# A change to a kernel

A Trainium2 kernel in Tile for eight cores. Each change is traced through the code before it is run; then its result is given, and at the end why.

## The reference

~~~python
import numpy as np
import jax
import jax.numpy as jnp
def _softmax(x, axis=-1):
    return jax.nn.softmax(x, axis=axis)
def _gelu(x):
    return jax.nn.gelu(x, approximate=True)
def _silu(x):
    return jax.nn.silu(x)
def _sigmoid(x):
    return jax.nn.sigmoid(x)
def _layernorm(x, axis=-1, eps=1e-05):
    m = jnp.mean(x, axis=axis, keepdims=True)
    v = jnp.var(x, axis=axis, keepdims=True)
    return (x - m) / jnp.sqrt(v + eps)
def _scatter_add(tgt, idx, src, axis=0):
    return tgt.at[idx].add(src)
def _segment_sum(src, seg, n):
    return jax.ops.segment_sum(src, seg, n)
kernel_name = 'mk_adj_preln_d1_adj_r2_d2340b'
def setup_float32(seed: int=0):
    np.random.seed(seed)
    _w = jnp.asarray
    def _rec_inputs():
        import jax
        import jax.numpy as jnp
        _gk = jax.random.key(0)
        x = -0.0005207 + 1.001 * jax.random.normal(jax.random.fold_in(_gk, 1), (8192, 128), jnp.float32)
        _a = jax.random.bernoulli(jax.random.fold_in(_gk, 2), 0.000244141, (8192, 8192))
        _a = jnp.logical_or(_a, jnp.swapaxes(_a, -1, -2))
        _a = jnp.logical_or(_a, jnp.eye(8192, dtype=bool))
        _af = _a.astype(jnp.float32)
        _af = _af * jax.random.uniform(jax.random.fold_in(_gk, 3), (8192, 8192), jnp.float32, 0.05, 1)
        adj = _af
        return (x, adj)
    x, adj = _rec_inputs()
    def _L0_gnn_setup():
        import jax, jax.numpy as jnp
        import numpy as np
        N = 4096
        D_IN = 128
        D_OUT = 128
        key = jax.random.key(0)
        k1, k2, k3 = jax.random.split(key, 3)
        x = jax.random.normal(k1, (N, D_IN), dtype=jnp.float32)
        adj = jax.random.uniform(k2, (N, N), dtype=jnp.float32)
        W = jax.random.normal(k3, (D_OUT, D_IN), dtype=jnp.float32) * (1.0 / np.sqrt(D_IN))
        return {'x': x, 'adj': adj, 'W': W}
    _L0_gnn_all = _L0_gnn_setup()
    _L0_gnn_in = {k: v for k, v in _L0_gnn_all.items() if k in ('W',)}
    del _L0_gnn_all
    return {'x': x, 'adj': adj, 'L0_gnn_W': _L0_gnn_in['W']}
def reference_float32(x, adj, L0_gnn_W):
    import jax
    import jax.numpy as jnp
    def _L0_gnn_ref(x, adj, W):
        import jax, jax.numpy as jnp
        import numpy as np
        N = 4096
        D_IN = 128
        D_OUT = 128
        A_hat = adj + jnp.eye(adj.shape[0], dtype=adj.dtype)
        d_inv_sqrt = jnp.sum(A_hat, axis=1) ** (-0.5)
        A_norm = d_inv_sqrt[:, None] * A_hat * d_inv_sqrt[None, :]
        support = x @ W.T
        out = A_norm @ support
        return jax.nn.relu(out)
    h = jnp.maximum(_layernorm(x, axis=-1), 0.0)
    x = x + _L0_gnn_ref(h, adj, L0_gnn_W)
    return x
_drawn_inputs = setup_float32
def setup_float32(seed=0):
    import zlib
    import numpy as np
    out = dict(_drawn_inputs(seed))
    spreads = {}
    factors = {}
    for name, (base, spread) in spreads.items():
        noise = np.random.default_rng([zlib.crc32(name.encode()), seed]).standard_normal(out[name].shape)
        drawn = base * np.exp(spread * noise) if base else spread * noise
        out[name] = jnp.asarray(drawn.astype(out[name].dtype))
    for name, factor in factors.items():
        out[name] = (out[name] * factor).astype(out[name].dtype)
    return out
def setup_inputs():
    return {k: jnp.asarray(v).astype(jnp.bfloat16) for k, v in setup_float32(0).items()}
def reference(**inputs):
    out = reference_float32(**{k: v.astype(jnp.float32) for k, v in inputs.items()})
    return jax.tree.map(lambda v: v.astype(jnp.bfloat16), out)
~~~

## The kernel

This version passes the check below.

~~~python
import concourse.bass as bass
from concourse import mybir
from concourse.masks import make_identity
F32 = mybir.dt.float32
BF = mybir.dt.bfloat16
U32 = mybir.dt.uint32
ACTF = mybir.ActivationFunctionType
ALU = mybir.AluOpType
ENG = mybir.EngineType
N = 8192
D = 128
R = 8
ROWS = N // R
NT = ROWS // 32
CA = 1600
EPS = 1e-5
UNITS = [2] * 15 + [1, 1]
LAG = 2
def input_shard_spec():
    s = ("core_a", "core_b", "hbm")
    return {"x": (s, None), "adj": (s, None)}
def kernel(tc, ins, outs):
    nc = tc.nc
    x, adj, w = ins["x"], ins["adj"], ins["L0_gnn_W"]
    out = outs[0]
    ne = len(UNITS)
    starts = [sum(UNITS[:e]) for e in range(ne)]
    unit_of = [e for e in range(ne) for _ in range(UNITS[e])]
    with (
        tc.sbuf_pool(name="big", bufs=1) as big,
        tc.psum_pool(name="ps", bufs=1) as ps,
        tc.psum_pool(name="ps2", bufs=2) as ps2,
    ):
        at = big.tile([128, NT, ROWS], U32, name="at")
        h_all = big.tile([128, NT, 2, D], BF, name="h_all")
        xin = big.tile([128, 8, 2048], BF, name="xin")
        gath = xin[:, 0:4, :].rearrange("p t x -> p (t x)").rearrange("p (r f z) -> p r f z", r=R, f=2)
        d_in = [big.tile([128, UNITS[e], 2], F32, name=f"d_in{e}") for e in range(ne)]
        d_out = [big.tile([16, UNITS[e], 2], F32, name=f"d_out{e}") for e in range(ne)]
        d_sq = [big.tile([16, UNITS[e], 2], F32, name=f"d_sq{e}") for e in range(ne)]
        ident = big.tile([128, 128], F32, name="ident")
        identb = big.tile([128, 128], BF, name="identb")
        sel = big.tile([128, 32], F32, name="sel")
        zero = big.tile([128, 512], BF, name="zero")
        xs = big.tile([128, 16, D], BF, name="xs")
        hs = big.tile([128, 16, D], BF, name="hs")
        st = big.tile([128, 16, 6], F32, name="st")
        mv = big.tile([128, 16, 2], F32, name="mv")
        rs = big.tile([128, 16], F32, name="rs")
        nb = big.tile([128, 16], F32, name="nb")
        wsb = big.tile([128, D], BF, name="wsb")
        wt = big.tile([128, D], BF, name="wt")
        pa = big.tile([128, NT], F32, name="pa")
        pd = big.tile([128, NT], F32, name="pd")
        junk_a = big.tile([128, CA], BF, name="junk_a")
        junk_d = big.tile([128, (2048 - CA) // 2], BF, name="junk_d")
        d32 = big.tile([32, 32], F32, name="d32")
        d_nat = big.tile([128, 2, 4], F32, name="d_nat")
        dh_nat = big.tile([128, 8, D], BF, name="dh_nat")
        oT = big.tile([128, ROWS], BF, name="oT")
        yv = big.tile([128, 2, 512], F32, name="yv")
        o_sb = big.tile([128, 2, 512], BF, name="o_sb")
        acc = [ps.tile([128, 512], F32, name=f"acc{k}") for k in range(2)]
        with (
            tc.collective(
                replica_groups=[list(range(R))],
                shared_outs=[h_all[:], gath] + [t[:] for t in d_in],
                sems=ne + 3,
            ) as cc,
            tc.manual_schedule(),
        ):
            make_identity(nc, ident[:])
            xp = x.rearrange("(g c a e) d -> g a c (e d)", g=8, c=4, a=16)
            for g in range(8):
                nc.gpsimd.dma_start(
                    xs[16 * g : 16 * g + 16, 0:8, :].rearrange("a (c e) d -> a c (e d)", e=2), xp[g]
                )
            for f in range(2):
                nc.scalar.dma_start(
                    xs[:, 8 + 4 * f : 12 + 4 * f, :],
                    x[512 * f : 512 * f + 512].rearrange("(p u) d -> p u d", u=4),
                )
            nc.scalar.dma_start(wsb[:], w[:, :])
            nc.vector.memset(zero[:], 0.0)
            x_units = {}
            def load(u):
                xt = xin[:, 2 * (u % 4) : 2 * (u % 4) + 2, :]
                for q in range(4):
                    nc.sync.dma_start(
                        xt[32 * q : 32 * q + 32],
                        adj[64 * u : 64 * u + 64, 2048 * q : 2048 * q + 2048].rearrange(
                            "(t b) x -> b t x", b=32
                        ),
                    )
                x_units[u] = xt
            def group(t):
                xt = x_units[t // 2]
                v = xt[:, t % 2, :]
                nc.vector.transpose(
                    out=at[:, :, 32 * t : 32 * t + 32],
                    in_=v.bitcast(U32).rearrange("p (s c a) -> p c s a", s=2, a=16),
                )
                n = (2048 - CA) // 2
                nc.scalar.activation(
                    out=junk_a[:], in_=v[:, 0:CA], func=ACTF.Copy, accum_out=pa[:, t : t + 1]
                )
                nc.vector.scalar_tensor_tensor(
                    out=junk_d[:],
                    in0=v[:, CA : CA + n],
                    scalar=1.0,
                    in1=v[:, CA + n : 2048],
                    op0=ALU.mult,
                    op1=ALU.add,
                    accum_out=pd[:, t : t + 1],
                )
            def layernorm(lo):
                for k in range(lo, lo + 8):
                    nc.vector.bn_stats(out=st[:, k, :], in_=xs[:, k, :])
                for k in range(lo, lo + 8):
                    nc.vector.bn_aggr(out=mv[:, k, :], in_=st[:, k, :])
                s = slice(lo, lo + 8)
                nc.vector.tensor_scalar(
                    out=rs[:, s], in0=mv[:, s, 1], scalar1=EPS, scalar2=None, op0=ALU.add
                )
                nc.scalar.activation(out=rs[:, s], in_=rs[:, s], func=ACTF.Sqrt)
                nc.vector.reciprocal(out=rs[:, s], in_=rs[:, s])
                nc.vector.scalar_tensor_tensor(
                    out=nb[:, s], in0=mv[:, s, 0], scalar=-1.0, in1=rs[:, s], op0=ALU.mult, op1=ALU.mult
                )
                for k in range(lo, lo + 8):
                    nc.gpsimd.tensor_scalar(
                        out=hs[:, k, :],
                        in0=xs[:, k, :],
                        scalar1=rs[:, k : k + 1],
                        scalar2=nb[:, k : k + 1],
                        op0=ALU.mult,
                        op1=ALU.add,
                    )
                nc.vector.tensor_scalar(
                    out=hs[:, s, :], in0=hs[:, s, :], scalar1=0.0, scalar2=None, op0=ALU.max
                )
            rowsum_ps = {}
            def combine(e):
                p = ps2.tile([16, UNITS[e], 2], F32, name="comb")
                s = slice(starts[e], starts[e] + UNITS[e])
                for par in range(2):
                    for k, part in enumerate((pa, pd)):
                        nc.tensor.matmul(
                            p[:, :, par], lhsT=sel[:, par::2], rhs=part[:, s], start=k == 0, stop=k == 1
                        )
                rowsum_ps[e] = p
            def invsqrt(e):
                nc.scalar.activation(out=d_sq[e][:], in_=rowsum_ps[e][:], func=ACTF.Sqrt, bias=1.0)
                nc.vector.reciprocal(out=d_out[e][:], in_=d_sq[e][:])
            def send_d(e):
                inc = cc.remote_dma_broadcast_einops(
                    d_in[e][:].rearrange("p t e -> p (t e)"),
                    d_out[e][:].rearrange("p t e -> p (t e)"),
                    remote_sem=cc.sems[e],
                    repeat="R a f -> S (R a) f",
                )
                cc.wait_inc(cc.sems[e], inc, acquire=[d_in[e][:]])
            def scale(e):
                s, n = starts[e], UNITS[e]
                if e >= ne - 2:
                    for k in range(n):
                        for par in range(2):
                            hv = h_all[:, s + k, par, :]
                            nc.vector.tensor_scalar(
                                out=hv, in0=hv, scalar1=d_in[e][:, k, par : par + 1], scalar2=None, op0=ALU.mult
                            )
                else:
                    hv = h_all[:, s : s + n].rearrange("p t e d -> p (t e) d")
                    dv = d_in[e][:].rearrange("p t e -> p (t e)").unsqueeze(2)
                    nc.gpsimd.tensor_tensor(
                        out=hv, in0=hv, in1=dv.to_broadcast([128, 2 * n, D]), op=ALU.mult
                    )
            atb = at[:].rearrange("p c i -> p (c i)").bitcast(BF).rearrange("p (c i e) -> p c e i", c=NT, e=2)
            def mm(c, par, i0, i1, stop=False):
                while i0 < i1:
                    bank = i0 // 512
                    hi = min(i1, 512 * bank + 512)
                    nc.tensor.matmul(
                        acc[bank][:, i0 - 512 * bank : hi - 512 * bank],
                        lhsT=h_all[:, c, par, :],
                        rhs=atb[:, c, par, i0:hi],
                        start=False,
                        stop=stop,
                        skip_group_check=True,
                    )
                    i0 = hi
            done = [[False] * ne for _ in range(ne)]
            def main(je, ie, i_bank=None, stop=False):
                blocks = [b for b in range(ie + 1) if not done[je][b]]
                if not blocks:
                    return
                runs = []
                for b in blocks:
                    lo, hi = 32 * starts[b], 32 * (starts[b] + UNITS[b])
                    if runs and runs[-1][1] == lo:
                        runs[-1][1] = hi
                    else:
                        runs.append([lo, hi])
                    done[je][b] = True
                for k in range(UNITS[je]):
                    for par in range(2):
                        for lo, hi in runs:
                            mm(starts[je] + k, par, lo, hi)
            for u in range(4):
                load(u)
            nc.gpsimd.tensor_copy(identb[:], ident[:])
            nc.gpsimd.tensor_add(sel[:], ident[:, 0:32], ident[:, 32:64])
            nc.gpsimd.tensor_add(sel[:], sel[:], ident[:, 64:96])
            nc.gpsimd.tensor_add(sel[:], sel[:], ident[:, 96:128])
            wps = ps2.tile([128, D], BF, name="wps")
            nc.tensor.transpose(wps[:], wsb[:], identb[:])
            for k in range(2):
                nc.tensor.matmul(acc[k][:], lhsT=zero[:, 0:128], rhs=zero[:], start=True, stop=False, skip_group_check=True)
            pending = None
            for t in range(NT):
                e = unit_of[t]
                group(t)
                if t % 2 == 1 and t // 2 + 4 < NT // 2:
                    load(t // 2 + 4)
                if t == 0:
                    nc.vector.tensor_copy(wt[:], wps[:])
                if t == 1:
                    layernorm(0)
                    inc = cc.remote_dma_broadcast_einops(
                        h_all[:].rearrange("p c e d -> p (c e d)"),
                        hs[:, 0:8, :].rearrange("p k d -> p (k d)"),
                        remote_sem=cc.sems[ne],
                        repeat="R (g a) f -> S (R a) (g f)",
                        sizes={"g": 8, "a": 16},
                    )
                    cc.wait_inc(cc.sems[ne], inc, acquire=[h_all[:]])
                if t == 8:
                    layernorm(8)
                if pending is not None:
                    invsqrt(pending)
                    send_d(pending)
                    if pending - 1 >= 0:
                        scale(pending - 1)
                    pending = None
                if t == starts[e] + UNITS[e] - 1:
                    combine(e)
                    last = e == ne - 1
                    if last:
                        invsqrt(e)
                        send_d(e)
                    else:
                        pending = e
                    if e >= LAG:
                        main(e - LAG, e)
                        if e % 2 == 1 or last:
                            for je in range(e - LAG):
                                main(je, e)
            dps = ps2.tile([32, 32], F32, name="comb")
            nc.tensor.matmul(dps[:], lhsT=pa[:], rhs=sel[:], start=True, stop=False)
            nc.tensor.matmul(dps[:], lhsT=pd[:], rhs=sel[:], start=False, stop=True)
            nc.scalar.activation(out=d32[:], in_=dps[:], func=ACTF.Sqrt, bias=1.0)
            nc.vector.reciprocal(out=d32[:], in_=d32[:])
            for f in range(2):
                nc.scalar.dma_start(
                    d_nat[:, f, :], d32[16 * f : 16 * f + 16, :]
                )
            scale(ne - 2)
            main(ne - 2, ne - 1)
            nc.gpsimd.tensor_tensor(
                out=dh_nat[:],
                in0=hs[:, 8:16, :],
                in1=d_nat[:].rearrange("p f u -> p (f u)").unsqueeze(2).to_broadcast([128, 8, D]),
                op=ALU.mult,
            )
            for f in range(2):
                for u in range(4):
                    nc.tensor.matmul(
                        acc[f][:, u::4],
                        lhsT=dh_nat[:, 4 * f + u, :],
                        rhs=identb[:],
                        start=False,
                        stop=False,
                        skip_group_check=True,
                    )
            scale(ne - 1)
            for f in range(2):
                k0 = starts[ne - 1]
                for k in range(UNITS[ne - 1]):
                    for par in range(2):
                        mm(k0 + k, par, 512 * f, 512 * f + 512, stop=(k == UNITS[ne - 1] - 1 and par == 1))
                if f == 0:
                    nc.scalar.copy(out=oT[:, 0:512], in_=acc[0][:])
                else:
                    nc.vector.tensor_copy(oT[:, 512:1024], acc[1][:])
            for f in range(2):
                y = ps.tile([128, 4, D], F32, name=f"y{f}")
                for u in range(4):
                    nc.tensor.matmul(
                        y[:, u, :], lhsT=oT[:, 512 * f + u : 512 * f + 512 : 4], rhs=wt[:], start=u == 0, stop=u == 3,
                        skip_group_check=True,
                    )
                yf = yv[:, f, :].rearrange("p (u d) -> p u d", u=4)
                nc.vector.tensor_tensor(
                    out=yf, in0=y[:], in1=d_nat[:, f, :].unsqueeze(2).to_broadcast([128, 4, D]), op=ALU.mult
                )
                nc.vector.scalar_tensor_tensor(
                    out=o_sb[:, f, :],
                    in0=yv[:, f, :],
                    scalar=0.0,
                    in1=xs[:, 8 + 4 * f : 12 + 4 * f, :].rearrange("p u d -> p (u d)"),
                    op0=ALU.max,
                    op1=ALU.add,
                )
                inc = cc.remote_dma_broadcast_einops(
                    gath[:, :, f, :],
                    o_sb[:, f, :],
                    remote_sem=cc.sems[ne + 1 + f],
                    repeat="R p f -> S p R f",
                )
                cc.wait_inc(cc.sems[ne + 1 + f], inc, acquire=[gath[:, :, f, :]])
            for f in range(2):
                nc.sync.dma_start(
                    out.rearrange("(r f p u) d -> f p r (u d)", r=R, f=2, u=4)[f], gath[:, :, f, :]
                )
~~~

## The check

Each version is built for the chip and then run in the instruction-level simulator with its race detector on. The run must end, and the outputs must be finite and agree with the reference within bounds. A version can fail by a data race, a semaphore race, a deadlock, NaN or inf, wrong values, a read of memory that it has not written, or a refusal by the build. The simulator fills memory that was never written with NaN and refuses most reads of bytes that still belong to an earlier tile. Tile gives a tile its slot at its first write; tiles of one tag take their slots in the order in which the code first writes them, while other ready work may be reordered; a deadlock over slots is found when the kernel is built.

## Change 1, to the kernel above

~~~diff
--- before.py
+++ after.py
@@ -12,9 +12,9 @@
 R = 8
 ROWS = N // R
 NT = ROWS // 32
-CA = 1600
+CA = 1664
 EPS = 1e-5
-UNITS = [2] * 15 + [1, 1]
+UNITS = [4, 4] + [2] * 11 + [1, 1]
 LAG = 2
 def input_shard_spec():
     s = ("core_a", "core_b", "hbm")
@@ -33,8 +33,8 @@
     ):
         at = big.tile([128, NT, ROWS], U32, name="at")
         h_all = big.tile([128, NT, 2, D], BF, name="h_all")
-        xin = big.tile([128, 8, 2048], BF, name="xin")
-        gath = xin[:, 0:4, :].rearrange("p t x -> p (t x)").rearrange("p (r f z) -> p r f z", r=R, f=2)
+        xin = [big.tile([128, 4, 2048], BF, name=f"xin{k}") for k in range(2)]
+        gath = xin[1][:].rearrange("p t x -> p (t x)").rearrange("p (r f z) -> p r f z", r=R, f=2)
         d_in = [big.tile([128, UNITS[e], 2], F32, name=f"d_in{e}") for e in range(ne)]
         d_out = [big.tile([16, UNITS[e], 2], F32, name=f"d_out{e}") for e in range(ne)]
         d_sq = [big.tile([16, UNITS[e], 2], F32, name=f"d_sq{e}") for e in range(ne)]
@@ -42,24 +42,27 @@
         identb = big.tile([128, 128], BF, name="identb")
         sel = big.tile([128, 32], F32, name="sel")
         zero = big.tile([128, 512], BF, name="zero")
-        xs = big.tile([128, 16, D], BF, name="xs")
-        hs = big.tile([128, 16, D], BF, name="hs")
-        st = big.tile([128, 16, 6], F32, name="st")
-        mv = big.tile([128, 16, 2], F32, name="mv")
-        rs = big.tile([128, 16], F32, name="rs")
-        nb = big.tile([128, 16], F32, name="nb")
+        xp = big.tile([128, 8, D], BF, name="xp")
+        xn = big.tile([128, 2, 4 * D], BF, name="xn")
+        hs = big.tile([128, 8, D], BF, name="hs")
+        st = big.tile([128, 8, 6], F32, name="st")
+        mv = big.tile([128, 8, 2], F32, name="mv")
+        rs = big.tile([128, 8], F32, name="rs")
+        nb = big.tile([128, 8], F32, name="nb")
+        hT = big.tile([128, ROWS], BF, name="hT")
+        hw = big.tile([128, 8, D], BF, name="hw")
         wsb = big.tile([128, D], BF, name="wsb")
         wt = big.tile([128, D], BF, name="wt")
         pa = big.tile([128, NT], F32, name="pa")
         pd = big.tile([128, NT], F32, name="pd")
         junk_a = big.tile([128, CA], BF, name="junk_a")
-        junk_d = big.tile([128, (2048 - CA) // 2], BF, name="junk_d")
-        d32 = big.tile([32, 32], F32, name="d32")
+        junk_d = big.tile([128, 1024], BF, name="junk_d")
+        d32 = big.tile([16, 2, 32], F32, name="d32")
         d_nat = big.tile([128, 2, 4], F32, name="d_nat")
-        dh_nat = big.tile([128, 8, D], BF, name="dh_nat")
         oT = big.tile([128, ROWS], BF, name="oT")
         yv = big.tile([128, 2, 512], F32, name="yv")
         o_sb = big.tile([128, 2, 512], BF, name="o_sb")
+        y = [ps.tile([128, 4, D], F32, name=f"y{k}") for k in range(2)]
         acc = [ps.tile([128, 512], F32, name=f"acc{k}") for k in range(2)]
         with (
             tc.collective(
@@ -70,75 +73,70 @@
             tc.manual_schedule(),
         ):
             make_identity(nc, ident[:])
-            xp = x.rearrange("(g c a e) d -> g a c (e d)", g=8, c=4, a=16)
-            for g in range(8):
-                nc.gpsimd.dma_start(
-                    xs[16 * g : 16 * g + 16, 0:8, :].rearrange("a (c e) d -> a c (e d)", e=2), xp[g]
-                )
-            for f in range(2):
-                nc.scalar.dma_start(
-                    xs[:, 8 + 4 * f : 12 + 4 * f, :],
-                    x[512 * f : 512 * f + 512].rearrange("(p u) d -> p u d", u=4),
-                )
+            xv = x.rearrange("(g c a e) d -> c g a (e d)", g=8, c=4, a=16)
+            for c in range(4):
+                nc.scalar.dma_start(xp[:, 2 * c : 2 * c + 2, :].rearrange("p e d -> p (e d)"), xv[c])
             nc.scalar.dma_start(wsb[:], w[:, :])
             nc.vector.memset(zero[:], 0.0)
-            x_units = {}
-            def load(u):
-                xt = xin[:, 2 * (u % 4) : 2 * (u % 4) + 2, :]
+            def slots(t, n):
+                if t >= NT - 2:
+                    return xin[0][:, t - NT + 2 : t - NT + 2 + n, :]
+                return xin[(t // 4) % 2][:, t % 4 : t % 4 + n, :]
+            def slot(t):
+                return slots(t, 1)[:, 0, :]
+            def load(t0, n):
+                xt = slots(t0, n)
                 for q in range(4):
                     nc.sync.dma_start(
                         xt[32 * q : 32 * q + 32],
-                        adj[64 * u : 64 * u + 64, 2048 * q : 2048 * q + 2048].rearrange(
+                        adj[32 * t0 : 32 * t0 + 32 * n, 2048 * q : 2048 * q + 2048].rearrange(
                             "(t b) x -> b t x", b=32
                         ),
                     )
-                x_units[u] = xt
-            def group(t):
-                xt = x_units[t // 2]
-                v = xt[:, t % 2, :]
-                nc.vector.transpose(
-                    out=at[:, :, 32 * t : 32 * t + 32],
-                    in_=v.bitcast(U32).rearrange("p (s c a) -> p c s a", s=2, a=16),
-                )
-                n = (2048 - CA) // 2
+            def sums(t, ca):
+                v = slot(t)
+                n = (2048 - ca) // 2
                 nc.scalar.activation(
-                    out=junk_a[:], in_=v[:, 0:CA], func=ACTF.Copy, accum_out=pa[:, t : t + 1]
+                    out=junk_a[:, 0:ca], in_=v[:, 0:ca], func=ACTF.Copy, accum_out=pa[:, t : t + 1]
                 )
                 nc.vector.scalar_tensor_tensor(
-                    out=junk_d[:],
-                    in0=v[:, CA : CA + n],
+                    out=junk_d[:, 0:n],
+                    in0=v[:, ca : ca + n],
                     scalar=1.0,
-                    in1=v[:, CA + n : 2048],
+                    in1=v[:, ca + n : 2048],
                     op0=ALU.mult,
                     op1=ALU.add,
                     accum_out=pd[:, t : t + 1],
                 )
-            def layernorm(lo):
-                for k in range(lo, lo + 8):
-                    nc.vector.bn_stats(out=st[:, k, :], in_=xs[:, k, :])
-                for k in range(lo, lo + 8):
+            def flip(t):
+                nc.vector.transpose(
+                    out=at[:, :, 32 * t : 32 * t + 32],
+                    in_=slot(t).bitcast(U32).rearrange("p (s c a) -> p c s a", s=2, a=16),
+                )
+            def layernorm():
+                for k in range(8):
+                    nc.vector.bn_stats(out=st[:, k, :], in_=xp[:, k, :])
+                for k in range(8):
                     nc.vector.bn_aggr(out=mv[:, k, :], in_=st[:, k, :])
-                s = slice(lo, lo + 8)
                 nc.vector.tensor_scalar(
-                    out=rs[:, s], in0=mv[:, s, 1], scalar1=EPS, scalar2=None, op0=ALU.add
-                )
-                nc.scalar.activation(out=rs[:, s], in_=rs[:, s], func=ACTF.Sqrt)
-                nc.vector.reciprocal(out=rs[:, s], in_=rs[:, s])
+                    out=rs[:], in0=mv[:, :, 1], scalar1=EPS, scalar2=None, op0=ALU.add
+                )
+                nc.scalar.activation(out=rs[:], in_=rs[:], func=ACTF.Sqrt)
+                nc.vector.reciprocal(out=rs[:], in_=rs[:])
                 nc.vector.scalar_tensor_tensor(
-                    out=nb[:, s], in0=mv[:, s, 0], scalar=-1.0, in1=rs[:, s], op0=ALU.mult, op1=ALU.mult
-                )
-                for k in range(lo, lo + 8):
-                    nc.gpsimd.tensor_scalar(
+                    out=nb[:], in0=mv[:, :, 0], scalar=-1.0, in1=rs[:], op0=ALU.mult, op1=ALU.mult
+                )
+                for k in range(8):
+                    eng = nc.gpsimd if k < 2 else nc.vector
+                    eng.tensor_scalar(
                         out=hs[:, k, :],
-                        in0=xs[:, k, :],
+                        in0=xp[:, k, :],
                         scalar1=rs[:, k : k + 1],
                         scalar2=nb[:, k : k + 1],
                         op0=ALU.mult,
                         op1=ALU.add,
                     )
-                nc.vector.tensor_scalar(
-                    out=hs[:, s, :], in0=hs[:, s, :], scalar1=0.0, scalar2=None, op0=ALU.max
-                )
+                nc.vector.tensor_scalar(out=hs[:], in0=hs[:], scalar1=0.0, scalar2=None, op0=ALU.max)
             rowsum_ps = {}
             def combine(e):
                 p = ps2.tile([16, UNITS[e], 2], F32, name="comb")
@@ -206,116 +204,142 @@
                     for par in range(2):
                         for lo, hi in runs:
                             mm(starts[je] + k, par, lo, hi)
-            for u in range(4):
-                load(u)
+            def own_degrees(f, eng):
+                dps = ps2.tile([16, 32], F32, name="comb")
+                s = slice(16 * f, 16 * f + 16)
+                nc.tensor.matmul(dps[:], lhsT=pa[:, s], rhs=sel[:], start=True, stop=False)
+                nc.tensor.matmul(dps[:], lhsT=pd[:, s], rhs=sel[:], start=False, stop=True)
+                nc.scalar.activation(out=d32[:, f, :], in_=dps[:], func=ACTF.Sqrt, bias=1.0)
+                nc.vector.reciprocal(out=d32[:, f, :], in_=d32[:, f, :])
+                eng.dma_start(d_nat[:, f, :], d32[:, f, :])
+            def self_term(f):
+                hv = hw[:, 4 * f : 4 * f + 4, :]
+                nc.gpsimd.tensor_tensor(
+                    out=hv, in0=hv, in1=d_nat[:, f, :].unsqueeze(2).to_broadcast([128, 4, D]), op=ALU.mult
+                )
+                nc.tensor.matmul(
+                    y[f][:], lhsT=identb[:], rhs=hv, start=True, stop=False, skip_group_check=True
+                )
+            nc.scalar.activation(out=rs[0:1, 0:1], in_=zero[0:1, 0:1], func=ACTF.Sqrt)
+            load(0, 1)
+            load(1, 1)
+            for t in (2, 4, 6):
+                load(t, 2)
             nc.gpsimd.tensor_copy(identb[:], ident[:])
             nc.gpsimd.tensor_add(sel[:], ident[:, 0:32], ident[:, 32:64])
             nc.gpsimd.tensor_add(sel[:], sel[:], ident[:, 64:96])
             nc.gpsimd.tensor_add(sel[:], sel[:], ident[:, 96:128])
-            wps = ps2.tile([128, D], BF, name="wps")
-            nc.tensor.transpose(wps[:], wsb[:], identb[:])
+            tp = ps.tile([128, 8, 128], BF, name="tp")
+            nc.tensor.transpose(tp[:, 0, :], wsb[:], identb[:])
             for k in range(2):
                 nc.tensor.matmul(acc[k][:], lhsT=zero[:, 0:128], rhs=zero[:], start=True, stop=False, skip_group_check=True)
+            layernorm()
+            nc.vector.tensor_copy(wt[:], tp[:, 0, :])
+            inc = cc.remote_dma_broadcast_einops(
+                h_all[:].rearrange("p c e d -> p (c e d)"),
+                hs[:].rearrange("p k d -> p (k d)"),
+                remote_sem=cc.sems[ne],
+                repeat="R (g a) f -> S (R a) (g f)",
+                sizes={"g": 8, "a": 16},
+            )
+            cc.wait_inc(cc.sems[ne], inc, acquire=[h_all[:]])
+            for k in range(8):
+                nc.tensor.transpose(tp[:, k, :], hs[:, k, :], identb[:])
             pending = None
             for t in range(NT):
                 e = unit_of[t]
-                group(t)
-                if t % 2 == 1 and t // 2 + 4 < NT // 2:
-                    load(t // 2 + 4)
-                if t == 0:
-                    nc.vector.tensor_copy(wt[:], wps[:])
-                if t == 1:
-                    layernorm(0)
-                    inc = cc.remote_dma_broadcast_einops(
-                        h_all[:].rearrange("p c e d -> p (c e d)"),
-                        hs[:, 0:8, :].rearrange("p k d -> p (k d)"),
-                        remote_sem=cc.sems[ne],
-                        repeat="R (g a) f -> S (R a) (g f)",
-                        sizes={"g": 8, "a": 16},
-                    )
-                    cc.wait_inc(cc.sems[ne], inc, acquire=[h_all[:]])
-                if t == 8:
-                    layernorm(8)
+                if t < NT - 1:
+                    sums(t, CA)
+                    flip(t)
+                else:
+                    sums(t, 1024)
+                if t == 3:
+                    hv = hT[:].rearrange("p (g c a z) -> p c g a z", g=8, c=4, a=16)
+                    for c in range(4):
+                        nc.scalar.copy(
+                            out=hv[:, c], in_=tp[:, 2 * c : 2 * c + 2, :].rearrange("p z (g a) -> p g a z", g=8)
+                        )
+                    for f in range(2):
+                        for u in range(4):
+                            nc.tensor.matmul(
+                                y[f][:, u, :],
+                                lhsT=hT[:, 512 * f + u : 512 * f + 512 : 4],
+                                rhs=wt[:],
+                                start=u == 0,
+                                stop=u == 3,
+                                skip_group_check=True,
+                            )
+                        nc.scalar.copy(out=hw[:, 4 * f : 4 * f + 4, :], in_=y[f][:])
+                if t % 2 == 1 and t + 8 < NT - 1:
+                    load(t + 7, 2)
+                if t == 25:
+                    load(30, 1)
+                    load(31, 1)
                 if pending is not None:
                     invsqrt(pending)
                     send_d(pending)
                     if pending - 1 >= 0:
                         scale(pending - 1)
                     pending = None
+                if t == 18:
+                    own_degrees(0, nc.gpsimd)
+                if t == 22:
+                    self_term(0)
+                if t == NT - 2:
+                    for f in range(2):
+                        nc.sync.dma_start(
+                            xn[:, f, :], x[512 * f : 512 * f + 512].rearrange("(p u) d -> p (u d)", u=4)
+                        )
                 if t == starts[e] + UNITS[e] - 1:
                     combine(e)
                     last = e == ne - 1
                     if last:
                         invsqrt(e)
                         send_d(e)
+                        own_degrees(1, nc.sync)
+                        flip(t)
                     else:
                         pending = e
                     if e >= LAG:
-                        main(e - LAG, e)
-                        if e % 2 == 1 or last:
-                            for je in range(e - LAG):
-                                main(je, e)
-            dps = ps2.tile([32, 32], F32, name="comb")
-            nc.tensor.matmul(dps[:], lhsT=pa[:], rhs=sel[:], start=True, stop=False)
-            nc.tensor.matmul(dps[:], lhsT=pd[:], rhs=sel[:], start=False, stop=True)
-            nc.scalar.activation(out=d32[:], in_=dps[:], func=ACTF.Sqrt, bias=1.0)
-            nc.vector.reciprocal(out=d32[:], in_=d32[:])
-            for f in range(2):
-                nc.scalar.dma_start(
-                    d_nat[:, f, :], d32[16 * f : 16 * f + 16, :]
-                )
+                        for je in range(e - LAG, -1, -1):
+                            main(je, e)
             scale(ne - 2)
             main(ne - 2, ne - 1)
-            nc.gpsimd.tensor_tensor(
-                out=dh_nat[:],
-                in0=hs[:, 8:16, :],
-                in1=d_nat[:].rearrange("p f u -> p (f u)").unsqueeze(2).to_broadcast([128, 8, D]),
-                op=ALU.mult,
-            )
-            for f in range(2):
-                for u in range(4):
-                    nc.tensor.matmul(
-                        acc[f][:, u::4],
-                        lhsT=dh_nat[:, 4 * f + u, :],
-                        rhs=identb[:],
-                        start=False,
-                        stop=False,
-                        skip_group_check=True,
-                    )
+            self_term(1)
             scale(ne - 1)
             for f in range(2):
                 k0 = starts[ne - 1]
                 for k in range(UNITS[ne - 1]):
                     for par in range(2):
                         mm(k0 + k, par, 512 * f, 512 * f + 512, stop=(k == UNITS[ne - 1] - 1 and par == 1))
-                if f == 0:
-                    nc.scalar.copy(out=oT[:, 0:512], in_=acc[0][:])
-                else:
-                    nc.vector.tensor_copy(oT[:, 512:1024], acc[1][:])
             for f in range(2):
-                y = ps.tile([128, 4, D], F32, name=f"y{f}")
+                o = 512 * f
+                nc.scalar.copy(out=oT[:, o : o + 256], in_=acc[f][:, 0:256])
+                nc.vector.tensor_copy(oT[:, o + 256 : o + 512], acc[f][:, 256:512])
                 for u in range(4):
                     nc.tensor.matmul(
-                        y[:, u, :], lhsT=oT[:, 512 * f + u : 512 * f + 512 : 4], rhs=wt[:], start=u == 0, stop=u == 3,
+                        y[f][:, u, :], lhsT=oT[:, o + u : o + 512 : 4], rhs=wt[:], start=False, stop=u == 3,
                         skip_group_check=True,
                     )
-                yf = yv[:, f, :].rearrange("p (u d) -> p u d", u=4)
-                nc.vector.tensor_tensor(
-                    out=yf, in0=y[:], in1=d_nat[:, f, :].unsqueeze(2).to_broadcast([128, 4, D]), op=ALU.mult
-                )
-                nc.vector.scalar_tensor_tensor(
-                    out=o_sb[:, f, :],
-                    in0=yv[:, f, :],
-                    scalar=0.0,
-                    in1=xs[:, 8 + 4 * f : 12 + 4 * f, :].rearrange("p u d -> p (u d)"),
-                    op0=ALU.max,
-                    op1=ALU.add,
-                )
+                if f == 0:
+                    for u in range(4):
+                        nc.scalar.activation(
+                            out=yv[:, f, 128 * u : 128 * u + 128], in_=y[f][:, u, :], func=ACTF.Relu,
+                            scale=d_nat[:, f, u : u + 1],
+                        )
+                    nc.vector.tensor_tensor(out=o_sb[:, f, :], in0=yv[:, f, :], in1=xn[:, f, :], op=ALU.add)
+                else:
+                    nc.vector.tensor_tensor(
+                        out=yv[:, f, :].rearrange("p (u d) -> p u d", u=4),
+                        in0=y[f][:],
+                        in1=d_nat[:, f, :].unsqueeze(2).to_broadcast([128, 4, D]),
+                        op=ALU.mult,
+                    )
+                    nc.vector.scalar_tensor_tensor(
+                        out=o_sb[:, f, :], in0=yv[:, f, :], scalar=0.0, in1=xn[:, f, :], op0=ALU.max, op1=ALU.add
+                    )
                 inc = cc.remote_dma_broadcast_einops(
-                    gath[:, :, f, :],
-                    o_sb[:, f, :],
-                    remote_sem=cc.sems[ne + 1 + f],
-                    repeat="R p f -> S p R f",
+                    gath[:, :, f, :], o_sb[:, f, :], remote_sem=cc.sems[ne + 1 + f], repeat="R p f -> S p R f"
                 )
                 cc.wait_inc(cc.sems[ne + 1 + f], inc, acquire=[gath[:, :, f, :]])
             for f in range(2):
~~~

### Trace

1. Hunks in order.
   - Constants: `CA` 1600→1664; `UNITS` becomes `[4, 4] + [2] * 11 + [1, 1]`, so `ne` goes 17→15 and the collective gets 18 semaphores.
   - `xin` becomes two tiles of 4 slots; `gath` is all of `xin[1]`.
   - `xs` is split into `xp` and `xn`; `hs`, `st`, `mv`, `rs`, `nb` are halved; `hT`, `hw` are new; `dh_nat` is gone; `d32` is [16,2,32]; `junk_d` is 1024 wide; `y` is allocated up front.
   - Loads: `xp` comes by four scalar DMAs; `slots`/`slot`/`load(t0, n)`, `sums`, `flip` and a one-pass `layernorm` replace the old helpers.
   - New `own_degrees`, `self_term` and a Sqrt warm-up; `tp` replaces `wps`; the h broadcast moves before the loop.
   - The loop gains the hW product, new load points, a late `flip(31)`, and a `main` sweep on every unit.
   - Tail: the self term enters `y`; `oT` copies are split over ScalarE and VectorE; f=0 uses Relu with a pointer scale.

2. Units. 8+22+2 = 32 = NT. Ends are t=3, 7, 9, 11, …, 29, 30, 31. Semaphores used: 0..14 for d, 15 for h, 16 and 17 for `gath`; `sems=ne + 3` = 18 covers them.

3. SBUF, in bytes per partition.
   - `at` 131072, `h_all` 16384, `xin` 32768: 180224.
   - `ident`, `identb`, `sel`, `zero`: 1920. `xp`, `xn`, `hs`: 6144. `st`, `mv`, `rs`, `nb`: 320. `hT`, `hw`: 4096. `wsb`, `wt`: 512. `pa`, `pd`: 256. `junk_a` 3328, `junk_d` 2048, `d32` 256, `d_nat` 32, `oT` 2048, `yv` 4096, `o_sb` 2048. Together 27104.
   - 45 small d tiles at 32: 1440.
   - Sum 208768, against about 212992 that the Trainium skill's SBUF page gives as usable on trn2. It fits, 4224 bytes under.

4. PSUM banks: `y0`, `y1`, `acc0`, `acc1`, `tp` (8·128·2 = 2048 bytes, one bank), and `comb` twice. That is 7 of 8.

5. `x` into `xp`. `xv[c]` is [8,16,256] and the destination [128,256]; both have 32768 elements in the order (g a), then (e d). Is the rank difference a refusal? The kept form `d_nat[:, f, :]` from a [16,32] piece already pairs unequal shapes, so element order governs. `xp[16g+a, 2c+e]` is row 128g+32c+2a+e, the same map as the old `xs` low half. The broadcast `(g a) f -> (R a) (g f)` still yields `h_all` chunk 4g+c. Correct.

6. Slots by hand. The initial loads fill t=0..7: `xin[0]` 0..3 and `xin[1]` 0..3.
   - At t=1, `load(8, 2)` goes to `xin[0][0:2]`, last read by t=0,1, whose `sums` and `flip` precede it.
   - At t=13, `load(20, 2)` goes to `xin[1][0:2]`, the old 12,13.
   - At t=21, `load(28, 2)` goes to `xin[1][0:2]`, the old 20,21.
   - At t=23, 31 < 31 is false.
   - At t=25, tiles 30 and 31 go to `xin[0]` 0 and 1, the old 24 and 25, both already issued.
   Every t is loaded once, before its use.

7. Remote writes into `gath`. Can a peer write `xin[1]` while this core still reads it? The last readers of `xin[1]` are t=28,29. A peer sends `o_sb` only after its `scale(ne - 1)`, which needs this core's `send_d(14)`. That needs the VectorE `reciprocal` into `d_out[14]`, behind `flip(29)` on VectorE, and the ScalarE Sqrt, behind `sums(29)` on ScalarE. The Trainium skill's PSUM page calls both queues strict FIFO. `flip(31)` does run after `send_d(14)`, but it reads `xin[0][:, 1, :]`, which is not `gath`. The special case `if t >= NT - 2` closes this.

8. Pipeline of `pending`. `combine(0)` at t=3; `invsqrt(0)`, `send_d(0)` at t=4; `scale(0)` at t=8; `main(0, 2)` at t=9. Middle: t=21 combines e=8 and sweeps je=6..0, and `scale(6)` ran at t=20. Last: t=30 does `scale(11)` then je=11..0; t=31 does `scale(12)` then je=12..0. Then `scale(13)` and `main(13, 14)`, and chunk 31 over both banks. All i × j blocks are covered once, those in `main` through `done`; `flip(31)` precedes `main(…, 14)` in the text. No unscaled read appears.

9. `comb` slots. At t=18, pending e=6 is read by `invsqrt` before `own_degrees(0, …)` writes; at t=31, `invsqrt(13)`, `combine(14)`, `invsqrt(14)`, `own_degrees(1)` follow in turn. Each reader is issued before the write that needs its slot two places later, so no cycle forms.

10. `tp`. The W transpose fills `tp[:, 0, :]`; `nc.vector.tensor_copy(wt[:], tp[:, 0, :])` precedes the hs transpose into the same slice, so Tile orders the overwrite. Transposes clear the bank's bits but not its data, and nothing accumulates there. All counts are even and aligned. `tp[:, 2c+z, 16g+a]` lands in `hT` column 128g+32c+2a+z, the natural row. Correct.

11. hW. `hT[:, 512f+u::4]` by `wt` gives partition p row 512f+4p+u. `start=u == 0` clears the bank once, and later columns overwrite where the bit is clear. The copy to `hw` finishes before `self_term` restarts `y[f]` through Tile's dependency. GpSimd touches only `hw` and `d_nat`, both SBUF.

12. `own_degrees`. For f=0 at t=18, `pa[:, 0:16]` and `pd` are written. Output [t,b] is row 512f+32t+b = 512f+4p+u, the flat order of [128,4]. For f=1 it follows `sums(31, 1024)`. With ca=1024, n=512, inside `junk_d`; with 1664, n=192 and 1664+384 = 2048.

13. Self term mathematics. `y[f]` is started by `identb` times d·(hW) over all 512 columns, setting every bit; the final `start=False` products add (A·D·h)W. Then relu(d·y)+x equals the reference, with the identity supplied once. Is the old `acc` self term left too? Its block and `dh_nat` are deleted, so it is not counted twice.

14. Split `oT` copies: ScalarE and VectorE both read `acc[f]`, one bank. The PSUM page makes even two reads a collision. Would they run together? Tile serialises any same-bank pair of two engines within a tensor, and `acc[f]` is one tensor. Both halves are written before the matmuls read `oT`.

15. Relu scale `d_nat[:, f, u : u + 1]` is a [128,1] fp32 pointer, legal on ScalarE. `xn` is filled at t=30 on the sync queue. The warm-up Sqrt reads `zero` after its memset, and `rs` is rewritten later.

16. Cross-engine stall. GpSimd waits for `d_in[8]`, then does `self_term(0)`, for which TensorE waits before `combine(9)`. Peers' sends of unit 8 depend on `combine(8)`, earlier on every TensorE queue, and otherwise only on work written before them. No cycle. Moving the h broadcast forward needs only `xp` and `layernorm`, and each core sends before it waits.

17. Weighing: no fault was found. The riskiest new access is the peers' write of `gath` over `xin[1]` beside the late `flip(31)`; it is closed by `return xin[0][:, t - NT + 2 : t - NT + 2 + n, :]`. The two-engine read of `acc[f]` comes next and rests on Tile's bank tracking. The forecast is a pass, with small doubt over SBUF space and the builder.

Verdict before the run: it passes the check (chance of passing: 86 in 100).

### Result

The version passed the check.

## Why change 1 passed

A near version gave wrong values:

~~~text
AssertionError: relative error 4.981931e-02 > 2e-2
assert 0.049819312348040615 < 0.02
~~~

From that version to this one:

~~~diff
--- before.py
+++ after.py
@@ -271,6 +271,9 @@
                             )
                         nc.scalar.copy(out=hw[:, 4 * f : 4 * f + 4, :], in_=y[f][:])
-                if t % 2 == 1 and t + 8 < NT:
+                if t % 2 == 1 and t + 8 < NT - 1:
                     load(t + 7, 2)
+                if t == 25:
+                    load(30, 1)
+                    load(31, 1)
                 if pending is not None:
                     invsqrt(pending)
~~~

The fragile place is the refill of the two slots shared by tiles 24, 25 and 30, 31. `slots` sends tiles from `NT - 2` on to `xin[0][:, 0:2]`, off the usual rotation, so that `xin[1]`, which is `gath`, stays free of late reads. Tiles 24 and 25 live in the same two slots, loaded at t=17 by `load(24, 2)`.

In the passing version `t + 8 < NT - 1` is false at t=23 (31 < 31). `load(30, 1)` and `load(31, 1)` are written at t=25, after `sums(25, CA)` and `flip(25)`, so both old tiles are used up first.

In the near version `t + 8 < NT` is true at t=23 (31 < 32), and `load(30, 2)` overwrites slots 0 and 1 one trip before tile 24 is read. Tile orders accesses as the code writes them, so t=24 and t=25 properly wait for that load and read rows of tiles 30 and 31. The bytes are written and ordered, hence no race and no NaN. The row sums and the transposed blocks of two tiles out of 32 on each core are wrong, which fits the finite error of 4.981931e-02. The message names no buffer; this cause is read from the code, and the differing lines leave no other. The deciding rule comes from the code: a slot may be reloaded only after its last reader in program order.

The trace in hindsight. The forecast was right. Step 6 decided it: it evaluated `31 < 31` as false at t=23 and placed tiles 30 and 31 in the slots of 24 and 25 after both had been read, exactly what the near version gets wrong.

Step 16 is false in "GpSimd waits for `d_in[8]`": at t=22 `pending` is 8, so `scale(pending - 1)` is `scale(7)` and reads `d_in[7]`. That unit was sent at t=20, so the absence of a cycle stands.

The pass settles the doubts left over SBUF space (208768 bytes, recounted) and the builder's acceptance of the unequal DMA shapes in step 5. Step 14's two-engine read of `acc[f]` rests on Tile's documented same-bank ordering; the simulator pass does not prove it on a chip.

To carry over. When the last tiles of a rotating buffer are sent to special slots, find which tile holds each of those slots at the trip of the load, and check that its last read is written before the load.
